# A change to a kernel

A Trainium2 kernel in raw Bass. Each change is traced through the code before it is run; then its result is given, and at the end why.

## The inputs

The reference program's inputs, by name, type and shape:

~~~text
L0_attn_hidden_states: float32 [2, 512, 512]
L0_attn_Wq: float32 [512, 4096]
L0_attn_bq: float32 [4096]
L0_attn_Wk: float32 [512, 4096]
L0_attn_bk: float32 [4096]
L0_attn_Wv: float32 [512, 4096]
L0_attn_bv: float32 [4096]
L0_attn_Wo: float32 [4096, 512]
L0_attn_bo: float32 [512]
L0_attn_gq: float32 [4096]
L0_attn_gk: float32 [4096]
L0_ffn_W_base: float32 [512, 512]
L0_ffn_b_base: float32 [512]
L0_ffn_W_gate: float32 [8, 512]
L0_ffn_W_thr: float32 [1, 512]
L0_ffn_b_thr: float32 [1]
L0_ffn_A: float32 [8, 16, 512]
L0_ffn_B: float32 [8, 512, 16]
~~~

## The kernel

This version passes the check below. Parts that the changes do not touch are left out, as marked.

~~~python
from contextlib import ExitStack
import concourse.bass as bass
from concourse import mybir
F32 = mybir.dt.float32
F32R = mybir.dt.float32r
F16 = mybir.dt.float16
ALU = mybir.AluOpType
ACT = mybir.ActivationFunctionType
AX = mybir.AxisListType
P = 128
def build(nc, x, w_qk, w_vo, tables, bo, w_base, w_in, b_t, b_base, b_thr, out):
    NT = x.shape[0]
    D = x.shape[2]
    C = D // P
    HEADS = w_qk.shape[0]
    INNER = HEADS * P
    PAIRS = HEADS // 2
    TB = NT // 2
    S = TB * P
    TOK = NT * P
    E = 8
    R = P // E
    IN = P + E + 1
    WIDE = 2 * P
    IN_STEP = w_in.shape[2]
# ... lines 26 to 31 left out
    ffn_top_scratch = nc.dram_tensor("ffn_top_scratch", [1, P, 4], F32, kind="Internal").ap()
    q_k_scratch = nc.dram_tensor("q_k_scratch", [HEADS, 2, P, 2, S], F32, kind="Internal").ap()
    with ExitStack() as ctx:
        def sb(name, shape, dt=F32, stack=ctx):
            return stack.enter_context(nc.sbuf_tensor(name, shape, dt))
# ... lines 37 to 39 left out
        SCORE, YB, VB, OB = 0, 4, 6, 7
        X_UP, W_UP, QK_UP, P_UP = 2.0 ** 9, 2.0 ** 14, 2.0 ** 9, 2.0 ** 14
        V_DOWN = 2.0 ** 15 / (D * W_UP * X_UP)
        Q_DOWN = 2.0 ** 14 / (D * W_UP * X_UP)
        O_DOWN = 0.5 / P_UP
# ... lines 45 to 60 left out
        wv_stage = sb("wv_stage", [P, C, 2 * P])
# ... lines 62 to 64 left out
        bt_hi = sb("bt_hi", [P, D], F16)
        bt_lo = sb("bt_lo", [P, D], F16)
# ... lines 67 to 109 left out
        with ExitStack() as a_only:
# ... lines 111 to 117 left out
            u_stage = sb("u_stage", [P, 2, 2 * D], F32, a_only)
# ... lines 119 to 126 left out
        oth = sb("oth", [P, 2, TOK], F16)
        otl = sb("otl", [P, 2, TOK], F16)
        o_t = sb("o_t", [P, 2, S])
        x_first = sb("x_first", [P, TB, S])
        with ExitStack() as v_only:
# ... lines 132 to 138 stand in the diff
        hw_lo = sb("hw_lo", [P, 2, S], F16)
        in_hi = sb("in_hi", [P, C, IN_STEP], F16)
        in_lo = sb("in_lo", [P, C, IN_STEP], F16)
        in_stage = sb("in_stage", [P, C, IN_STEP])
        bt_stage = sb("bt_stage", [P, D])
        ffn_tops = sb("ffn_tops", [P, P, 4])
        wo_hi = sb("wo_hi", [P, 2, 2, D], F16)
        wo_lo = sb("wo_lo", [P, 2, 2, D], F16)
        qk_in = sb("qk_in", [P, 4, 2, S])
        k_hi = sb("k_hi", [P, 2, S], F16)
        k_lo = sb("k_lo", [P, 2, S], F16)
        rms_row = sb("rms_row", [P, 2, TOK])
        def factors(b):
# ... lines 152 to 158 stand in the diff
                return x_first[:, t, :]
            return qk_in[:, 2:4, :, :].rearrange("p a w n -> p (a w) n")[:, t - TB, :]
        hw = rms_row[:, 0, :].rearrange("p (b n) -> p b n", b=2)
        bb = wv_stage[:, 0:2, :].rearrange("p a n -> p (a n)")
        g_e = sb("g_e", [P, NT, E])
# ... lines 164 to 166 left out
        ffn_top = sb("ffn_top", [P, 4])
        ffn_most = sb("ffn_most", [P, 4])
        ffn_by = sb("ffn_by", [P, 7])
        wb_up = sb("wb_up", [P, 1])
        bt_up = sb("bt_up", [P, 1])
# ... lines 172 to 209 left out
        wv_lo_ready = sem("wv_lo_ready")
# ... lines 211 to 220 left out
        inv_ready = sem("inv_ready")
# ... lines 222 to 264 left out
        w_low_ready = sem("w_low_ready")
# ... lines 266 to 281 left out
        wb_loaded = sem("wb_loaded")
        thr_loaded = sem("thr_loaded")
        x_first_loaded = sem("x_first_loaded")
# ... lines 285 to 287 left out
        ffn_top_ready = sem("ffn_top_ready")
        ffn_top_stored = sem("ffn_top_stored")
        ffn_tops_loaded = sem("ffn_tops_loaded")
        ffn_by_ready = sem("ffn_by_ready")
        ffn_hi_ready = sem("ffn_hi_ready")
        ffn_lo_ready = sem("ffn_lo_ready")
# ... lines 294 to 317 left out
        PARTS = 7
        FORMED = PAIRS // 2 - 2
# ... lines 320 to 345 left out
        def formed(c, odd, j):
            if j < 3:
                g = (2, 3, 3)[j]
                return j == 1, g, 4 * (c - 2) + g, 1 - odd
            g = (j - 3) // 2
            return j % 2 == 1, g, 4 * (c - 1) + g, odd
        block = ctx.enter_context(nc.Block())
        @block.sync
        def _(sp):
# ... lines 355 to 420 left out
            sp.dma_start(wv_stage[:, :, :].rearrange("p c n -> p (c n)"), w_vo[0]).then_inc(wv_loaded, 16)
# ... lines 422 to 433 left out
            sp.dma_start(tops_v[:, :], vo_top_scratch[0:1].broadcast_to([P, P])).then_inc(v_tops_loaded, 16)
# ... lines 435 to 448 left out
            sp.dma_start(tops_o[:, :], vo_top_scratch[1:2].broadcast_to([P, P])).then_inc(o_tops_loaded, 16)
            sp.wait_ge(wv_lo_ready, 2)
            sp.dma_start(wv_stage[:, :, :].rearrange("p c n -> p (c n)"), w_vo[1]).then_inc(wv_loaded, 16)
            for s in range(2, 4):
                load_qk(0, s)
            def load_wv(p):
                sp.wait_ge(wv_lo_ready, 2 * p + 4)
# ... lines 456 to 467 left out
            def step(p, s, first=False, weights=False, more=True):
                n = 4 * p + s
                if more:
                    sp.wait_ge(scores_ready, 4 * n + 4)
                    load_qk(p + 1, s)
                    if s == 1 and not first:
                        load_wo(p)
                    if s == 3 and weights:
                        load_wv(p)
                sp.wait_ge(high_ready, 4 * n + 4)
                sp.sem_inc(begun, 1)
                if not (first and s < 2):
                    sp.wait_ge(o_product, n - 1)
                    sp.sem_inc(begun, 1)
                sp.dma_start_transpose(pair_k[:, s % 2, 0].rearrange("p i k q -> p (i k) q"),
                                       pair_q[:, 0].rearrange("p i k -> p (i k)")).then_inc(high_turned, 16)
                sp.wait_ge(low_ready, 4 * n + 4)
                sp.sem_inc(begun, 1)
                sp.dma_start_transpose(pair_k[:, s % 2, 1].rearrange("p i k q -> p (i k) q"),
                                       pair_q[:, 1].rearrange("p i k -> p (i k)")).then_inc(low_turned, 16)
# ... lines 488 to 494 left out
            for s in range(4):
                step(1, s, weights=True)
# ... lines 497 to 500 left out
                    store_last(s)
                if s == 2:
                    sp.dma_start(in_stage[:, :, :], w_in).then_inc(in_loaded, 16)
                if s == 3:
                    sp.dma_start(bt_stage[:, :], b_t).then_inc(bt_loaded, 16)
# ... lines 506 to 511 stand in the diff
                    if j == 4:
                        sp.wait_ge(w_low_ready, PARTS * c)
                        load_both(c)
            for j in range(8):
                step(PAIRS - 4 + j // 4, j % 4)
                if j == 0:
                    sp.wait_ge(wv_lo_ready, 8)
# ... lines 519 to 545 stand in the diff
                sp.dma_start(x_again(t), x[t]).then_inc(x_reloaded, 16)
            for t, by, count in ((0, 1, 1), (1, 1, 2), (2, 0, 1), (3, 0, 2), (4, 1, 3), (5, 0, 3), (6, 0, 4),
                                 (7, 1, 4)):
                sp.wait_ge(out_ready[by], count)
                sp.dma_start(out[t], y[:, t, :]).then_inc(out_stored, 16)
            sp.wait_ge(out_stored, 16 * NT)
        @block.gpsimd
        def _(pool):
# ... lines 554 to 561 left out
            def inverse_root(dst, src, done):
                roots[0] += 1
                pool.wait_ge(var_ready, roots[0])
                pool.tensor_tensor(dst, src, minus_half[:, 0:src.shape[1]], ALU.pow).then_inc(done, 1)
            def ln_roots(stage, t, k):
                inverse_root(rstd[:, stage, t:t + k], var_eps[:, stage, t:t + k], rstd_ready)
# ... lines 568 to 646 left out
            def split_weights(hi_ready, lo_ready, count, lo, stage, hi, up, done):
                pool.wait_ge(hi_ready, count)
                pool.sem_inc(begun, 1)
                pool.tensor_scalar(stage, stage, up, 1.0, ALU.mult, ALU.mult).then_inc(w_scaled, 1)
                pool.wait_ge(w_scaled, done)
                pool.tensor_tensor(lo, stage, hi, ALU.subtract).then_inc(lo_ready, 1)
# ... lines 653 to 675 left out
            def add_squares(pos, done):
                par, g = BY_BATCH[pos]
                w, cols = g % 2, slice(g // 2 * S, (g // 2 + 1) * S)
                pool.wait_ge(acc_ready, done)
# ... lines 680 to 712 left out
            def split_o(s, n):
                sl, b = s % 2, s // 2
# ... lines 715 to 717 left out
                pool.tensor_copy(oth[:, sl, cols], o_t[:, sl, :]).then_inc(oth_ready, 1)
# ... lines 719 to 726 left out
            def form_c_and_b(b):
                pool.wait_ge(w_formed, PARTS * b + 2)
# ... lines 729 to 731 left out
            def form_e_and_f(b):
                pool.tensor_tensor(w_source(W_E), first_w[:, 0, :], second_w[:, 1, :], ALU.add).then_inc(w_formed, 1)
                pool.wait_ge(w_formed, PARTS * b + 4)
                pool.tensor_tensor(w_source(W_F), second_w[:, 0, :], first_w[:, 0, :],
                                   ALU.subtract).then_inc(w_formed, 1)
            def form_g(b):
                pool.wait_ge(w_formed, PARTS * b + 3)
# ... lines 739 to 741 left out
            def low_w(b, k):
                pool.wait_ge(w_high_ready, PARTS * b + k + 1)
                pool.tensor_tensor(flat(w_low(k)), w_source(k), flat(w_high(k)),
                                   ALU.subtract).then_inc(w_low_ready, 1)
# ... lines 746 to 752 left out
            def last_wv(k):
                def some():
                    c = 2 - 2 * k
                    split_weights(wv_hi_ready, wv_lo_ready, 9 + k, wv_lo[:, k, c:c + 2, :], wv_stage[:, c:c + 2, :],
                                  wv_hi[:, k, c:c + 2, :], v_up[:, :], 2 * PAIRS - 1 + k)
                return some
            def step(p, s, par, prepare=True, weights=True, values=False, part=None, early=None, late=None, more=0):
                n = 4 * p + s
                split_o((s - 2) % 4, n - 2)
                if early:
                    early()
                if prepare:
                    scale_k(p + s // 2, (s + 2) % 4)
                if weights:
                    if s == 0:
                        split_wo(p, par, 1, n - 2 if values else 2 * p + 4 + more)
                    if s == 1 and values:
                        split_wv(p + 1, 1 - par, 0, n - 2)
                    if s == 2 and values:
                        split_wv(p + 1, 1 - par, 2, n - 2)
                    if s == 3:
                        split_wo(p + 1, 1 - par, 0, n - 2 if values else 2 * p + 5 + more)
                if prepare:
                    low_k((s + 2) % 4, n + 2)
                if part:
                    begins, g, gi, slot = part
                    if not begins:
                        split_sums(g, gi)
                if late:
                    late()
            def building(c, j):
                def some():
                    if j == 0:
                        form_g(c - 1)
                    if j == 1:
                        low_w(c - 1, W_C)
                        low_w(c - 1, W_A)
                    if j == 2:
                        low_w(c - 1, W_E)
                        low_w(c - 1, W_B)
                    if j == 3:
                        low_w(c - 1, W_D)
                        low_w(c - 1, W_G)
                    if j == 5:
                        scale_first(c)
                    if j == 6:
                        form_c_and_b(c)
                    if j == 7:
                        form_e_and_f(c)
                return some
            def last_low_w(c):
                return lambda: low_w(c - 1, W_F)
            def two_pairs(c, odd, last=False):
                for j in range(8):
                    if last and j > 4:
                        part, late = formed(c, odd, j) if j < 7 else None, last_wv(j - 5) if j < 7 else None
                    else:
                        part, late = formed(c, odd, j), building(c, j)
                    step(2 * c + j // 4, j % 4, j // 4, part=part, early=last_low_w(c) if j == 4 else None, late=late,
                         more=2 if last and j == 7 else 0)
# ... lines 813 to 824 left out
            for s in range(4):
                step(1, s, 1, values=True, late=building(0, 4 + s))
            for j in range(8):
                step(2 + j // 4, j % 4, j // 4, values=j < 4, part=formed(1, 1, j) if j > 2 else None,
                     early=last_low_w(1) if j == 4 else None, late=building(1, j))
            with pool.Fori(1, FORMED // 2) as i:
# ... lines 831 to 854 stand in the diff
                pool.tensor_tensor(y[:, t, :], y[:, t, :], x_again(t), ALU.add).then_inc(out_ready[0], 1)
            ln_roots(1, 0, TB)
            ln_roots(2, 0, TB)
            ln_roots(1, TB, TB)
            ln_roots(2, TB, TB)
# ... lines 860 to 869 left out
        def _(act):
            def high_wa(h, slot):
                act.wait_ge(qk_up_ready, h + 1)
                for w in range(2):
                    act.activation(wa_hi[:, slot, w], wa_stage[:, slot, w], ACT.Copy,
                                   scale=qk_up[:, slot, w:w + 1]).then_inc(wa_hi_ready, 1)
            def norm_x(*tiles):
                for t in tiles:
                    act.wait_ge(nmr_ready, t // 2 + 1)
                    act.activation(y[:, t, :], y[:, t, :], ACT.Identity, bias=nmr[:, 0, t:t + 1],
                                   scale=rstd[:, 0, t:t + 1]).then_inc(x_normed[0], 1)
            def high_x(b):
                for t in range(TB * b, TB * b + TB):
                    act.wait_ge(x_turned, t + 1)
                    act.activation(xh[:, :, t * P:(t + 1) * P],
                                   ps[:, X[t], :].rearrange("p (c n) -> p c n", c=C), ACT.Copy,
                                   scale=X_UP).then_inc(xh_ready, 1)
# ... lines 887 to 895 left out
            def bias_columns(h, par):
                act.activation(q_k_bias[:, par, :], tab[:, 0:2, bass.ds(h, 1)].rearrange(
                    "p w a -> p (w a)"), ACT.Copy, scale=X_UP).then_inc(bias_ready, 1)
            def square(par, g, slot, count):
                w, b = g % 2, g // 2
                act.wait_ge(qk_product, count)
                act.activation(squares[:, par, w, b * S:(b + 1) * S], ps[:, 4 * par + g, :],
                               ACT.Square, bias=q_k_bias[:, par, w:w + 1],
                               scale=qk_down[:, slot, w:w + 1]).then_inc(sq_ready, 1)
            def query(par, g, slot):
# ... lines 906 to 908 left out
                act.activation(pair(qk_out[:, par, b, 1, :])[:, 0, :], ps[:, 4 * par + g, :], ACT.Identity,
                               bias=q_b[:, slot:slot + 1], scale=Q_DOWN).then_inc(q_hi_ready, 1)
# ... lines 911 to 956 left out
            def split_wv(pair, slot, c):
                act.activation(wv_hi[:, slot, c:c + 2, :], wv_stage[:, c:c + 2, :],
                               ACT.Copy, scale=v_up[:, :]).then_inc(wv_hi_ready, 1)
            def split_wo(pair, slot, h):
                act.activation(wo_hi[:, slot, h, :], wo_stage[:, h, :], ACT.Copy,
                               scale=o_up[:, :]).then_inc(wo_hi_ready, 1)
# ... lines 963 to 980 left out
            def evacuate_v(item, tile, bank, v=vh):
                act.wait_ge(v_product, item)
                act.activation(v[:, tile:tile + 2, :], ps[:, bank, :].rearrange("p (t n) -> p t n", t=2),
                               ACT.Copy, scale=V_DOWN).then_inc(vh_ready, 1)
            def high_k(s, m):
                act.wait_ge(qk_scaled, m + 1)
                act.activation(k_hi[:, s % 2, :], qk_in[:, s, 0, :], ACT.Copy).then_inc(qk_hi_ready, 1)
            def spread(b, bank):
                act.wait_ge(rms_spread, b + 1)
                act.activation(factors(b), ps[:, bank, :], ACT.Copy, scale=QK_UP).then_inc(rms_row_ready, 1)
# ... lines 991 to 995 left out
            def evacuate_o(h, s, n):
                act.wait_ge(o_product, n + 1)
                act.sem_inc(begun, 1)
                act.activation(o_t[:, s % 2, :], ps[:, OB, :], ACT.Identity, bias=tab[:, 4, bass.ds(h, 1)],
                               scale=O_DOWN).then_inc(o_t_ready, 1)
# ... lines 1001 to 1009 left out
            def square_left(stage, t, means):
                act.wait_ge(scores_ready, 16 * PAIRS)
                act.wait_ge(mean_ready, means)
                act.activation(xh[:, t % TB, :].bitcast(F32), x_again(t) if stage == 3 else y[:, t, :], ACT.Square,
                               bias=neg_mean[:, stage, t:t + 1],
                               accum_out=left_sq[:, stage, t:t + 1]).then_inc(left_ready, 1)
            def exponentials(n, sl, i):
                act.wait_ge(max_ready, 4 * n + i + 1)
                act.activation(ps[:, SCORE + i, :], ps[:, SCORE + i, :], ACT.Exp, bias=neg_max[:, sl, i:i + 1],
                               scale=-1.0, accum_out=row_sum[:, sl, i:i + 1]).then_inc(exp_ready, 1)
            def high_halves(n, sl, i, first=False):
                if i == 0:
                    act.wait_ge(inv_ready, n + 1)
                    if not first:
                        act.wait_ge(high_turned, 16 * n)
                act.activation(pair_q[:, 0, i, :], ps[:, SCORE + i, :], ACT.Identity,
                               scale=row_inv[:, sl, i:i + 1]).then_inc(high_ready, 1)
            def output(p, s):
                evacuate_o(2 * p + s % 2 - (0 if s >= 2 else 2), (s - 2) % 4, 4 * p + s - 2)
            def save_c(gi):
                act.wait_ge(v_part, PARTS * gi + 2)
                act.activation(c_s[:, :], WORK, ACT.Copy, scale=V_DOWN).then_inc(v_copied, 1)
            def copy_root():
                act.activation(WORK, ROOT, ACT.Copy).then_inc(v_copied, 1)
            def high_second(g, gi, slot, last):
                tile = first_tile(g) + 2 * last
                act.wait_ge(v_part, PARTS * gi + (7 if last else 4))
                act.activation(second_values(slot)[0][:, tile, :], WORK, ACT.Copy,
                               scale=V_DOWN).then_inc(k_high_ready, 1)
            def high_w(b, k):
                act.activation(w_high(k).rearrange("p c n -> p (c n)"), w_source(k),
                               ACT.Copy).then_inc(w_high_ready, 1)
            def evacuate_single(i, tile, v):
                act.wait_ge(v_product, 17 + i)
                act.activation(v[0][:, tile, :], WORK, ACT.Copy, scale=V_DOWN).then_inc(vh_ready, 1)
            def step(p, s, par, weights, value=None, prepare=True, between=None, part=None, build=None, alone=None):
                n = 4 * p + s
                sl = s % 2
                begins, g, gi, slot = part or (None, None, None, None)
                output(p, s)
                if between:
                    between()
                if begins is False:
                    act.wait_ge(k_low_ready, 2 * gi + 1)
                    copy_root()
                for i in range(TB):
                    exponentials(n, sl, i)
                if begins:
                    save_c(gi)
                if prepare:
                    high_k((s + 2) % 4, n + 2)
                if begins:
                    act.wait_ge(v_copied, 4 * gi + 1)
                    copy_root()
                if begins is False:
                    act.wait_ge(q_sum_ready, 2 * gi + 2)
                    copy_root()
                for i in range(TB):
                    high_halves(n, sl, i)
                if value:
                    bank, v = value
                    evacuate_v(n + 2, 2 * ((s + 1) % 4), bank, v)
                if part:
                    high_second(g, gi, slot, not begins)
                if alone is not None:
                    evacuate_single(*single(alone))
                weights()
                if build:
                    build()
            def building(c, j):
                b = c - 1
                def read(k):
                    if not isinstance(c, int) or c > 1:
                        act.wait_ge(v_part, 4 * PARTS * b - PARTS + k + 1)
                def some():
                    if j == 1:
                        act.wait_ge(w_formed, PARTS * b + PARTS)
                        read(W_E)
                        high_w(b, W_C)
                        high_w(b, W_A)
                        high_w(b, W_E)
                    if j == 2:
                        read(W_D)
                        high_w(b, W_B)
                        high_w(b, W_D)
                    if j == 3:
                        read(W_F)
                        high_w(b, W_G)
                        high_w(b, W_F)
                return some
            def first_steps():
# ... lines 1101 to 1123 left out
                evacuate_v(4, 6, YB)
# ... lines 1125 to 1152 left out
            def nothing():
                pass
            plain = (VB, vh)
            beside = (OB, second_values(0)[0])
            def wo_parts(p, par, s):
                return wo_part(p + 1, 1 - par, s - 2, 8 * p) if s > 1 else nothing
            def last_wv(k):
                def some():
# ... lines 1161 to 1166 stand in the diff
                    build = building(c, j) if j in (1, 2, 3) else last_wv(j - 4) if last and j in (4, 5) else None
                    step(p, s, par, wo_parts(p, par, s), part=formed(c, odd, j) if not last or j < 7 else None,
                         build=build, alone=0 if last and j == 7 else None)
            act.wait_ge(v_bias_ready, 1)
            first_steps()
            step(1, 0, 1, wv_part(2, 0, 0), plain)
            step(1, 1, 1, wv_part(2, 0, 2), plain)
            step(1, 2, 1, wo_parts(1, 1, 2), plain)
            step(1, 3, 1, wo_parts(1, 1, 3), plain)
            step(2, 0, 0, wv_part(3, 1, 0), plain)
            step(2, 1, 0, wv_part(3, 1, 2), plain, build=building(1, 1))
            for par in range(2):
                for b in range(2):
                    act.wait_ge(stored[par][b], 16 * PAIRS)
            step(2, 2, 0, wo_parts(2, 0, 2), plain, build=building(1, 2))
            step(2, 3, 0, wo_parts(2, 0, 3), beside, part=formed(1, 1, 3), build=building(1, 3))
            for s in range(4):
                step(3, s, 1, wo_parts(3, 1, s), beside if s < 3 else None, part=formed(1, 1, 4 + s))
            with act.Fori(1, FORMED // 2) as i:
# ... lines 1186 to 1206 stand in the diff
                act.wait_ge(z_ready[1], 2 * b + 2)
                for t in range(TB * b, TB * b + TB):
                    act.activation(y[:, t, :], y[:, t, :], ACT.Identity,
                                   bias=nmr[:, 1, t:t + 1]).then_inc(y_shifted, 1)
            def make_z(b):
                act.wait_ge(nmr_ready, 6 + 2 * b)
                for k in range(0, TB, 2):
# ... lines 1214 to 1216 left out
                    act.activation(z[:, k, :], y[:, t, :], ACT.Identity, bias=nmr[:, 2, t:t + 1],
                                   scale=rstd[:, 2, t:t + 1]).then_inc(z_ready[0], 1)
            def high_z(b, tiles):
                for t in (TB * b + k for k in tiles):
                    act.wait_ge(z_turned, t + 1)
                    act.activation(zh[:, :, t * P:(t + 1) * P],
                                   ps[:, Z[b][t % TB], :].rearrange("p (c n) -> p c n", c=C),
                                   ACT.Copy, scale=X_UP).then_inc(zh_ready, 1)
            def gate_exps(b):
                gb = slice(TB * b, TB * b + TB)
                act.wait_ge(gate_in, 2 * b + 1)
                act.activation(g_e[:, gb, :], g_e[:, gb, :], ACT.Exp, scale=ffn_by[:, 2:3]).then_inc(gate_exp, 1)
                act.wait_ge(gate_in, 2 * b + 2)
                act.activation(g_s[:, 1, gb], g_s[:, 0, gb], ACT.Exp, scale=-1.0).then_inc(gate_exp, 1)
            def high_hw(b):
                act.wait_ge(hw_turned, b + 1)
                act.activation(hw_hi[:, b, :], ps[:, HW[b], :], ACT.Copy, scale=H_DOWN).then_inc(hw_hi_ready, 1)
            def norm_ffn(t, count):
# ... lines 1235 to 1241 stand in the diff
            last_high(1)
            for t in range(TB - 1):
                square_left(2, t, TB + t + 1)
            square_left(1, TB, 2 * TB + 1)
            make_z(0)
# ... lines 1247 to 1269 left out
        def _(pe):
# ... lines 1271 to 1390 left out
            def scores(n, s, first=False):
                sl = s % 2
# ... lines 1393 to 1454 left out
            def one_tile(i, tile, v):
# ... lines 1456 to 1464 left out
                for c in range(C):
                    if c // 2 == i // 4:
                        k = (W_D, W_A)[c // 2]
                        weights = w_high(k)[:, c % 2], w_low(k)[:, c % 2]
                    else:
                        weights = wv_hi[:, i // 4, c], wv_lo[:, i // 4, c]
                    ins = three(WORK, (xh[:, c, cols], xl[:, c, cols]), weights, c == 0, c == C - 1)
                ins.then_inc(v_product, 1)
            def step(p, s, par, value=None, part=None, b=None, v=(vh, vl), ready=None, alone=None):
                n = 4 * p + s
                pe.wait_ge(qk_lo_ready, n + 1)
                scores(n, s)
                if part:
                    first_products(*part[0:3], b)
                if alone is not None:
                    one_tile(*single(alone))
                if value is not None:
                    if value == OB:
                        pe.wait_ge(o_t_ready, n - 1)
                    values(p, s, par, n, value)
                rows(p, s, par, n)
                if part:
                    last_products(*part[0:3], b)
                if value == OB:
                    pe.wait_ge(vl_ready, n + 2)
                if ready:
                    pe.wait_ge(*ready)
                attend(n - 1, (s - 1) % 2, (s - 1) % 4 // 2, v=v)
# ... lines 1493 to 1501 left out
            def two_pairs(c, odd, last=False):
                for j in range(8):
                    ends = last and j == 7
                    step(2 * c + j // 4, j % 4, j // 4, part=None if ends else formed(c, odd, j), b=c - 1,
                         v=attended(j, odd), ready=values_ready(c, j), alone=0 if ends else None)
# ... lines 1507 to 1673 left out
        def _(dve):
# ... lines 1675 to 1939 left out
            def scores_down(n, h, sl, b):
                dve.tensor_scalar(score_down[:, sl, :], rms[:, NT * b:NT * b + TB + 1], exp_scale[:, bass.ds(h, 1)],
                                  None, ALU.mult).then_inc(score_down_ready, 1)
            def low_wv(pair, c):
                dve.wait_ge(wv_hi_ready, 2 * pair + c // 2 + 1)
                dve.scalar_tensor_tensor(out=wv_lo[:, pair, c:c + 2, :], in0=wv_stage[:, c:c + 2, :], scalar=v_up[:, :],
                                         in1=wv_hi[:, pair, c:c + 2, :], op0=ALU.mult,
                                         op1=ALU.subtract).then_inc(wv_lo_ready, 1)
            def low_wo(h):
                dve.wait_ge(wo_hi_ready, h + 1)
                dve.scalar_tensor_tensor(out=wo_lo[:, 0, h, :], in0=wo_stage[:, h, :], scalar=o_up[:, :],
                                         in1=wo_hi[:, 0, h, :], op0=ALU.mult,
                                         op1=ALU.subtract).then_inc(wo_lo_ready, 1)
# ... lines 1953 to 1980 left out
            def split_v(item, tile, bank, v=(vh, vl)):
                dve.wait_ge(vh_ready, item)
                dve.scalar_tensor_tensor(out=v[1][:, tile:tile + 2, :],
                                         in0=ps[:, bank, :].rearrange("p (t n) -> p t n", t=2),
                                         scalar=V_DOWN, in1=v[0][:, tile:tile + 2, :], op0=ALU.mult,
                                         op1=ALU.subtract).then_inc(vl_ready, 1)
            def add_y(count, tile, bank, to=None):
                dve.wait_ge(y_product, count)
                to = tile if to is None else to
# ... lines 1990 to 2016 left out
            def maxima(n, sl):
                dve.wait_ge(score_down_ready, n + 1)
                dve.sem_inc(begun, 1)
                for i in range(TB):
                    dve.wait_ge(scores_ready, 4 * n + i + 1)
                    dve.tensor_scalar(ps[:, SCORE + i, :], ps[:, SCORE + i, :], score_down[:, sl, i:i + 1], None,
                                      ALU.mult, ALU.min, accum_out=neg_max[:, sl, i:i + 1]).then_inc(max_ready, 1)
            def inverses(n, sl):
                dve.wait_ge(exp_ready, 4 * n + 4)
                dve.reciprocal(row_rec[:, sl, :], row_sum[:, sl, :]).then_inc(rec_ready, 1)
                dve.wait_ge(rec_ready, n + 1)
                dve.tensor_scalar(row_inv[:, sl, :], row_rec[:, sl, :], P_UP, None,
                                  ALU.mult).then_inc(inv_ready, 1)
# ... lines 2030 to 2037 left out
            def add_rows(s, n, to=None):
                if to is not None:
                    for k in range(2):
                        add_y(2 * n - 5 + k, 2 * ((s + 1) % 4) + k, YB + k, to).then_inc(y_added, 1)
                else:
                    tiles = slice(2 * ((s + 1) % 4), 2 * ((s + 1) % 4) + 2)
                    dve.wait_ge(y_product, 2 * n - 4)
                    dve.scalar_tensor_tensor(out=y[:, tiles, :], in0=ps[:, YB:YB + 2, :], scalar=y_down[:, :],
                                             in1=y[:, tiles, :], op0=ALU.mult, op1=ALU.add).then_inc(y_added, 2)
            plain = (VB, (vh, vl))
            beside = (OB, second_values(0))
            def first_sums(gi):
                dve.wait_ge(v_part, PARTS * gi + 6)
# ... lines 2051 to 2056 left out
            def low_second(g, gi, slot, last):
                tile = first_tile(g) + 2 * last
                hi, lo = second_values(slot)
                dve.wait_ge(k_high_ready, 2 * gi + last + 1)
                dve.scalar_tensor_tensor(out=lo[:, tile, :], in0=WORK, scalar=V_DOWN, in1=hi[:, tile, :],
# ... lines 2062 to 2066 left out
            def step(p, s, par, value=None, rows=True, down=True, to=None, part=None, alone=None):
                n = 4 * p + s
                sl = s % 2
                begins, g, gi, slot = part or (None, None, None, None)
                maxima(n, sl)
# ... lines 2072 to 2077 stand in the diff
                    bank, v = value
                    split_v(n + 2, 2 * ((s + 1) % 4), bank, v)
                if part:
# ... lines 2081 to 2088 stand in the diff
            inverses(0, 0)
            for i in range(TB):
                if i == TB - 1:
                    dve.wait_ge(qk_product, 8 * PAIRS)
                low_halves(0, 0, i, True)
            dve.wait_ge(stored[1][1], 16 * (PAIRS - 1))
            store_k(1, 1, 3, 8 * PAIRS)
            split_v(1, 0, VB)
            low_wv(1, 0)
            maxima(1, 1)
            inverses(1, 1)
            mean_squares(1, YB + 1)
            split_v(2, 2, YB)
            for i in range(TB):
                low_halves(1, 1, i)
            low_wv(1, 2)
            split_v(3, 4, VB)
            first_keys(1, YB + 1)
# ... lines 2107 to 2119 stand in the diff
            dve.wait_ge(y_set, 16)
            add_rows(3, 3, NT - 1)
            def largest_of_last(k, loaded, count, weights):
                dve.wait_ge(loaded, count)
                dve.tensor_reduce(ffn_top[:, k:k + 1], weights, AX.X, ALU.max,
# ... lines 2125 to 2147 stand in the diff
                dve.tensor_scalar(ffn_by[:, 4:5], ffn_most[:, 0:1], ffn_most[:, 1:2], LEAST, ALU.max, ALU.max)
                link(dve.tensor_scalar(ffn_by[:, 0:1], ffn_most[:, 2:3], LEAST, 1.0 / W_UP, ALU.max, ALU.mult))
                dve.reciprocal(ffn_by[:, 1:2], ffn_by[:, 0:1])
                dve.tensor_scalar(ffn_by[:, 2:3], ffn_by[:, 0:1], 1.0 / X_UP, None, ALU.mult)
                link(dve.tensor_scalar(ffn_by[:, 3:4], ffn_most[:, 3:4], ffn_by[:, 0:1], 1.0 / (X_UP * H_DOWN * W_UP),
                                       ALU.mult, ALU.mult))
                link(dve.tensor_scalar(ffn_by[:, 5:6], ffn_by[:, 4:5], 1.0 / (X_UP * W_UP), ffn_by[:, 3:4],
                                       ALU.mult, ALU.max))
                link(dve.reciprocal(ffn_by[:, 6:7], ffn_by[:, 5:6]))
# ... lines 2157 to 2169 stand in the diff
                if t < TB:
                    dve.wait_ge(x_first_loaded, 16 * TB)
                else:
                    dve.wait_ge(x_reloaded, 16 * TB)
                dve.scalar_tensor_tensor(out=y[:, t, :], in0=y[:, t, :], scalar=rstd[:, 1, t:t + 1],
                                         in1=x_again(t), op0=ALU.mult, op1=ALU.add,
                                         accum_out=total[:, 2, t:t + 1]).then_inc(x_added, 1)
            def add_all_x(b, between):
                for t in range(TB * b, TB * b + TB):
# ... lines 2179 to 2182 left out
                    if t == TB * b or t == TB * b + 2:
                        between((t - TB * b) // 2)
# ... lines 2185 to 2202 left out
            def over_experts(b, k):
                return g_s[:, k, TB * b:TB * b + TB].unsqueeze(2).broadcast_to([P, TB, E])
# ... lines 2205 to 2245 left out
            def add_ffn(t):
                dve.wait_ge(y_shifted, t + 1)
                dve.wait_ge(ffn_normed, t + 1)
                dve.tensor_tensor(y[:, t, :], y[:, t, :], x_again(t), ALU.add).then_inc(out_ready[1], 1)
# ... lines 2250 to 2253 left out
            add_y(added + 1, 6, YB).then_inc(y_added, 1)
# ... lines 2255 to 2268 left out
            add_y(added, 7, YB + 1).then_inc(y_added, 1)
# ... lines 2270 to 2361 left out
def kernel(L0_attn_hidden_states, L0_attn_Wq, L0_attn_bq, L0_attn_Wk, L0_attn_bk, L0_attn_Wv, L0_attn_bv,
# ... lines 2363 to 2368 left out
    D, C = x.shape[-1], x.shape[-1] // P
# ... lines 2370 to 2373 left out
    def chunks(w):
# ... lines 2375 to 2404 left out
~~~

## The check

Each version is built for the chip and then run in the instruction-level simulator with its race detector on. The run must end, and the outputs must be finite and agree with the reference within bounds. A version can fail by a data race, a semaphore race, a deadlock, NaN or inf, wrong values, a read of memory that it has not written, or a refusal by the build. The simulator fills memory that was never written with NaN and refuses most reads of bytes that still belong to an earlier tile. The race detector takes semaphore waits and drains, with what follows from them, as order. Queue order serves between TensorE's matmuls and transposes, except in the row-tile case below; on another engine it does not order a compute instruction's write after an earlier compute instruction's read, whatever the distance. It also counts as data races, when nothing orders them, two engines on one PSUM bank and 32-partition quadrant, reads included; two matmuls from different row tiles of one tiling mode into one bank and quadrant; and two Pool instructions in which different Q7 cores both read or both write the same 16 partitions, the cores being counted from each operand's start partition. A wait on an engine's compute instruction covers its earlier compute instructions. Most reads of SBUF or PSUM bytes last written under another tensor's name are refused, padding included.

## Change 1, to the kernel above

~~~diff
--- before.py
+++ after.py
@@ -132,7 +132,7 @@
             v_b = sb("v_b", [P, 2, 2, NT, 2 * P], F16, v_only)
             w_form_b = sb("w_form_b", [P, 3, 2, 2, 2 * P], F16, v_only)
             c_s = sb("c_s", [P, 2 * P], F32, v_only)
-        sb("where_queries_lie", [P, 2048])
+        wb_stage = sb("wb_stage", [P, C, D])
         wb_hi = sb("wb_hi", [P, C, D], F16)
         wb_lo = sb("wb_lo", [P, C, D], F16)
         hw_hi = sb("hw_hi", [P, 2, S], F16)
@@ -152,7 +152,6 @@
             return rms_row[:, 0, b * S:(b + 1) * S]
         def pair(ap):
             return ap.bitcast(F16).rearrange("p (w n) -> p w n", w=2)
-        wb_stage = x_first[:, :, :]
         z = qk_in[:, 0:2, :, :].rearrange("p a w n -> p (a w) n")
         def x_again(t):
             if t < TB:
@@ -506,6 +505,8 @@
             for par in range(2):
                 for b in range(2):
                     sp.wait_ge(stored[par][b], 16 * PAIRS)
+            for k in (0, 2):
+                sp.dma_start(wb_stage[:, k:k + 2, :], w_base[:, k:k + 2, :]).then_inc(wb_loaded, 16)
             with sp.Fori(1, FORMED) as c:
                 for j in range(8):
                     step(2 * c + j // 4, j % 4)
@@ -519,27 +520,22 @@
                     for pair, c in ((PAIRS - 2, 2), (PAIRS - 1, 0)):
                         sp.dma_start(wv_stage[:, c:c + 2, :].rearrange("p c n -> p (c n)"),
                                      w_vo[pair, :, 2 * P * c:2 * P * (c + 2)]).then_inc(wv_loaded, 16)
-                if j == 4:
-                    sp.wait_ge(w_low_ready, PARTS * FORMED)
-                    for k in (0, 2):
-                        sp.dma_start(wb_stage[:, k:k + 2, :], w_base[:, k:k + 2, :]).then_inc(wb_loaded, 16)
+                if j == 1:
+                    sp.wait_ge(ffn_top_ready, 4)
+                    sp.dma_start(ffn_top_scratch[0], ffn_top[:, :]).then_inc(ffn_top_stored, 16)
+                if j == 2:
+                    sp.wait_ge(ffn_top_stored, 16)
+                    sp.dma_start(ffn_tops[:, :, :], ffn_top_scratch.broadcast_to([P, P, 4])).then_inc(ffn_tops_loaded, 16)
+            sp.wait_ge(w_low_ready, PARTS * FORMED)
             for s in range(4):
                 step(PAIRS - 2, s)
-                if s == 1:
-                    sp.wait_ge(ffn_top_ready, 4)
-                    sp.dma_start(ffn_top_scratch[0], ffn_top[:, :]).then_inc(ffn_top_stored, 16)
-                if s == 2:
-                    sp.wait_ge(ffn_top_stored, 16)
-                    sp.dma_start(ffn_tops[:, :, :], ffn_top_scratch.broadcast_to([P, P, 4])).then_inc(ffn_tops_loaded, 16)
+                sp.dma_start(x_again(s), x[s]).then_inc(x_first_loaded, 16)
             sp.dma_start(thr_bias[:, :], b_thr).then_inc(thr_loaded, 16)
             step(PAIRS - 1, 0, more=False)
             step(PAIRS - 1, 1, more=False)
             sp.wait_ge(wv_lo_ready, 10)
             sp.dma_start(bb, b_base).then_inc(bb_loaded, 16)
             step(PAIRS - 1, 2, more=False)
-            sp.wait_ge(ffn_lo_ready, C)
-            for t in range(TB):
-                sp.dma_start(x_again(t), x[t]).then_inc(x_first_loaded, 16)
             step(PAIRS - 1, 3, more=False)
             sp.wait_ge(scores_ready, 16 * PAIRS)
             for t in range(TB, NT):
@@ -831,24 +827,21 @@
                 two_pairs(2 * i, 0)
                 two_pairs(2 * i + 1, 1)
             two_pairs(FORMED, 0, last=True)
-            for s in range(4):
-                step(PAIRS - 2, s, 0, more=2)
-            step(PAIRS - 1, 0, 1, more=2)
-            step(PAIRS - 1, 1, 1, weights=False)
-            def low_base(c):
-                split_weights(ffn_hi_ready, ffn_lo_ready, c + 1, wb_lo[:, c, :], wb_stage[:, c, :],
-                              wb_hi[:, c, :], wb_up[:, :], 2 * PAIRS + 5 + c)
-            low_base(0)
-            low_base(1)
+            def low_base(c, done):
+                return lambda: split_weights(ffn_hi_ready, ffn_lo_ready, c + 1, wb_lo[:, c, :], wb_stage[:, c, :],
+                                             wb_hi[:, c, :], wb_up[:, :], done)
+            def low_others(k, done):
+                lo, stage, hi, up = ((bt_lo[:, :], bt_stage[:, :], bt_hi[:, :], bt_up[:, :]),
+                                     (in_lo[:, :, 0:IN], in_stage[:, :, 0:IN], in_hi[:, :, 0:IN], ffn_by[:, 1:2]))[k]
+                return lambda: split_weights(ffn_hi_ready, ffn_lo_ready, C + 1 + k, lo, stage, hi, up, done)
+            step(PAIRS - 2, 0, 0, more=2, late=low_base(0, 2 * PAIRS + 3))
+            step(PAIRS - 2, 1, 0, late=low_base(1, 2 * PAIRS + 4))
+            step(PAIRS - 2, 2, 0, late=low_base(2, 2 * PAIRS + 5))
+            step(PAIRS - 2, 3, 0, more=5, late=low_base(3, 2 * PAIRS + 7))
+            step(PAIRS - 1, 0, 1, more=6, late=low_others(0, 2 * PAIRS + 9))
+            step(PAIRS - 1, 1, 1, weights=False, late=low_others(1, 2 * PAIRS + 10))
             step(PAIRS - 1, 2, 1, prepare=False, weights=False)
-            low_base(2)
-            low_base(3)
             step(PAIRS - 1, 3, 1, prepare=False, weights=False)
-            pool.wait_ge(inv_ready, 4 * PAIRS)
-            split_weights(ffn_hi_ready, ffn_lo_ready, C + 1, bt_lo[:, :], bt_stage[:, :], bt_hi[:, :],
-                          bt_up[:, :], 2 * PAIRS + 9)
-            split_weights(ffn_hi_ready, ffn_lo_ready, C + 2, in_lo[:, :, 0:IN], in_stage[:, :, 0:IN],
-                          in_hi[:, :, 0:IN], ffn_by[:, 1:2], 2 * PAIRS + 10)
             def add_ffn(t):
                 pool.wait_ge(y_shifted, t + 1)
                 pool.wait_ge(ffn_normed, t + 1)
@@ -1161,6 +1154,17 @@
                     act.wait_ge(wv_loaded, 16 * 6)
                     split_wv(PAIRS - 2 + k, k, 2 - 2 * k)
                 return some
+            def high_base(*chunks):
+                def some():
+                    act.wait_ge(ffn_by_ready, 1)
+                    for c in chunks:
+                        act.activation(wb_hi[:, c, :], wb_stage[:, c, :], ACT.Copy,
+                                       scale=wb_up[:, :]).then_inc(ffn_hi_ready, 1)
+                return some
+            def high_others():
+                act.activation(bt_hi[:, :], bt_stage[:, :], ACT.Copy, scale=bt_up[:, :]).then_inc(ffn_hi_ready, 1)
+                act.activation(in_hi[:, :, 0:IN], in_stage[:, :, 0:IN], ACT.Copy,
+                               scale=ffn_by[:, 1:2]).then_inc(ffn_hi_ready, 1)
             def two_pairs(c, odd, last=False):
                 for j in range(8):
                     p, s, par = 2 * c + j // 4, j % 4, j // 4
@@ -1186,21 +1190,11 @@
                 two_pairs(2 * i, 0)
                 two_pairs(2 * i + 1, 1)
             two_pairs(FORMED, 0, last=True)
+            after = (high_base(0, 1), high_base(2, 3), None, high_others)
             for s in range(4):
-                step(PAIRS - 2, s, 0, wo_parts(PAIRS - 2, 0, s), alone=s + 1)
-            def high_base(*chunks):
-                def some():
-                    act.wait_ge(ffn_by_ready, 1)
-                    for c in chunks:
-                        act.activation(wb_hi[:, c, :], wb_stage[:, c, :], ACT.Copy,
-                                       scale=wb_up[:, :]).then_inc(ffn_hi_ready, 1)
-                return some
-            def high_others():
-                act.activation(bt_hi[:, :], bt_stage[:, :], ACT.Copy, scale=bt_up[:, :]).then_inc(ffn_hi_ready, 1)
-                act.activation(in_hi[:, :, 0:IN], in_stage[:, :, 0:IN], ACT.Copy,
-                               scale=ffn_by[:, 1:2]).then_inc(ffn_hi_ready, 1)
-            step(PAIRS - 1, 0, 1, high_base(0, 1), alone=5)
-            step(PAIRS - 1, 1, 1, high_base(2, 3), alone=6)
+                step(PAIRS - 2, s, 0, wo_parts(PAIRS - 2, 0, s), alone=s + 1, build=after[s])
+            step(PAIRS - 1, 0, 1, nothing, alone=5)
+            step(PAIRS - 1, 1, 1, nothing, alone=6)
             step(PAIRS - 1, 2, 1, nothing, prepare=False, alone=7)
             def shift(b):
                 act.wait_ge(nmr_ready, 5 + 2 * b)
@@ -1235,7 +1229,7 @@
                 act.wait_ge(nmr_ready, count)
                 act.activation(x_again(t), x_again(t), ACT.Identity, bias=nmr[:, 3, t:t + 1],
                                scale=rstd[:, 3, t:t + 1]).then_inc(ffn_normed, 1)
-            step(PAIRS - 1, 3, 1, nothing, prepare=False, between=high_others)
+            step(PAIRS - 1, 3, 1, nothing, prepare=False)
             for t in range(TB):
                 square_left(1, t, t + 1)
             last_high(0)
@@ -2072,6 +2066,8 @@
                 if begins is False:
                     first_sums(gi)
                 inverses(n, sl)
+                if down:
+                    scores_down(n + 1, 2 * p + (s + 1) % 2 + (2 if s == 3 else 0), 1 - sl, (s + 1) % 4 // 2)
                 for i in range(TB):
                     low_halves(n, sl, i)
                 if value:
@@ -2081,8 +2077,6 @@
                     low_second(g, gi, slot, not begins)
                 if alone is not None:
                     split_single(*single(alone))
-                if down:
-                    scores_down(n + 1, 2 * p + (s + 1) % 2 + (2 if s == 3 else 0), 1 - sl, (s + 1) % 4 // 2)
                 if rows:
                     add_rows(s, n, to)
             maxima(0, 0)
@@ -2107,13 +2101,13 @@
             dve.wait_ge(rms_ready, 2)
             scores_down(2, 0, 0, 1)
             first_low_k(1)
+            maxima(2, 0)
             low_wo(0)
-            maxima(2, 0)
-            low_wo(1)
             inverses(2, 0)
-            split_v(4, 6, YB)
             for i in range(TB):
                 low_halves(2, 0, i)
+            split_v(4, 6, YB)
+            low_wo(1)
             scores_down(3, 1, 1, 1)
             step(0, 3, 0, plain, rows=False)
             dve.wait_ge(y_down_ready, 1)
@@ -2125,23 +2119,6 @@
                                   apply_absolute_value=True).then_inc(ffn_top_ready, 1)
             def largest_of_base(k):
                 largest_of_last(k, wb_loaded, 32, wb_stage[:, 2 * k:2 * k + 2, :].rearrange("p c n -> p (c n)"))
-            def two_pairs(c, odd, more=None):
-                for j in range(8):
-                    ends = more and j == 7
-                    step(2 * c + j // 4, j % 4, j // 4, part=None if ends else formed(c, odd, j), alone=0 if ends else None)
-                    if more and j > 5:
-                        more(j - 6)
-            for s in range(4):
-                step(1, s, 1, plain, to=NT - 1 if s < 3 else None)
-            for s in range(3):
-                step(2, s, 0, plain)
-            step(2, 3, 0, beside, part=formed(1, 1, 3))
-            for s in range(4):
-                step(3, s, 1, beside if s < 3 else None, part=formed(1, 1, 4 + s))
-            with dve.Fori(1, FORMED // 2) as i:
-                two_pairs(2 * i, 0)
-                two_pairs(2 * i + 1, 1)
-            two_pairs(FORMED, 0, largest_of_base)
             def last_factors():
                 dve.wait_ge(ffn_tops_loaded, 16)
                 link(dve.tensor_reduce(ffn_most[:, :], ffn_tops[:, :, :].rearrange("p q w -> p w q"), AX.X, ALU.max))
@@ -2157,13 +2134,31 @@
                 link(dve.tensor_scalar(wb_up[:, :], ffn_by[:, 6:7], 1.0 / X_UP, None, ALU.mult))
                 dve.tensor_scalar(bt_up[:, :], ffn_by[:, 6:7], ffn_by[:, 0:1], 1.0 / (X_UP * H_DOWN),
                                   ALU.mult, ALU.mult).then_inc(ffn_by_ready, 1)
-            step(PAIRS - 2, 0, 0, alone=1)
+            def two_pairs(c, odd, more=None):
+                for j in range(8):
+                    ends = more and j == 7
+                    step(2 * c + j // 4, j % 4, j // 4, part=None if ends else formed(c, odd, j), alone=0 if ends else None)
+                    if more and j == 4:
+                        more()
+            for s in range(4):
+                step(1, s, 1, plain, to=NT - 1 if s < 3 else None)
+            for s in range(3):
+                step(2, s, 0, plain)
+            step(2, 3, 0, beside, part=formed(1, 1, 3))
+            largest_of_base(0)
+            step(3, 0, 1, beside, part=formed(1, 1, 4))
+            largest_of_base(1)
+            step(3, 1, 1, beside, part=formed(1, 1, 5))
             largest_of_last(2, in_loaded, 16, in_stage[:, :, :].rearrange("p c n -> p (c n)"))
-            step(PAIRS - 2, 1, 0, alone=2)
+            step(3, 2, 1, beside, part=formed(1, 1, 6))
             largest_of_last(3, bt_loaded, 16, bt_stage[:, :])
-            step(PAIRS - 2, 2, 0, alone=3)
-            step(PAIRS - 2, 3, 0, alone=4)
-            last_factors()
+            step(3, 3, 1, part=formed(1, 1, 7))
+            with dve.Fori(1, FORMED // 2) as i:
+                two_pairs(2 * i, 0)
+                two_pairs(2 * i + 1, 1)
+            two_pairs(FORMED, 0, last_factors)
+            for s in range(4):
+                step(PAIRS - 2, s, 0, alone=s + 1)
             step(PAIRS - 1, 0, 1, alone=5)
             step(PAIRS - 1, 1, 1, alone=6)
             def add_x(t):
~~~

### Trace

1. The hunks, in order.
- Allocation: the 8192-byte pad `sb("where_queries_lie", [P, 2048])` becomes `wb_stage`, `[P, C, D]` F32. The old alias of `wb_stage` onto `x_first` goes.
- SP: both `w_base` loads (`wb_loaded`) move ahead of the `Fori`. The `ffn_top` store and `ffn_tops` load move to j==1 and j==2 of the eight steps of pairs PAIRS-4 and PAIRS-3. The x loads into `x_first` move to steps of pair PAIRS-2, after `w_low_ready`.
- Pool: the low halves of base, bt and in move into steps, with new `w_scaled` counts. A wait on `inv_ready` goes.
- ACT: `high_base` and `high_others` move to PAIRS-2 steps 0, 1 and 3.
- DVE: `scores_down` moves before `low_halves`. Step (0,2) is reordered. The four largest-value reductions move to pairs 2 and 3, and `last_factors` to j==4 of the last `two_pairs`.

2. Sizes. The code uses chunks 0..3 and banks of S = 512, so C = 4, D = 512, NT = 8. `wb_stage` takes 4*512*4 = 8192 bytes, the same as the pad of 2048*4. The space total and all later addresses are unchanged.

3. What else lies at that address? `with ExitStack() as v_only:` allocates `v_b` (2*2*8*256*2 = 16384 bytes), `w_form_b` (6144) and `c_s` (1024), then closes. The next `sb` call is the changed one. Leaving the context frees the three, so the next allocations take those bytes again: `wb_stage` at offsets 0 to 8192 from where `v_b` starts, `wb_hi` 8192 to 12288, `wb_lo` 12288 to 16384. The new `wb_stage` therefore covers the whole of `v_b[:, 0]`. The pad was never accessed, so it kept that half of `v_b` clear of everything.

4. Is that half of `v_b` live while `wb_stage` is? The body of `second_values` is left out, but its results are hi and lo tensors indexed by tile, with two slots. `v_b`, `[P, 2, 2, NT, 2 * P]` F16, has that shape: two slots, two halves, NT tiles of 256. Whichever leading index is the slot, bytes 0 to 8192 hold hi values of slot 0. `beside = (OB, second_values(0)[0])` in ACT is first used in `step(2, 3, 0, ... beside, ...)`: `evacuate_v` writes tiles 0 and 1 there. `c_s`, freed with it, is written in the loop by `save_c`, so the freed names are indeed used inside the block.

5. Last use. `formed` gives slot `odd` for j >= 3. With c = FORMED = PAIRS//2 - 2 and odd = 0 the slot is 0, and these values belong to pair 2*FORMED + 3 = PAIRS - 1. Slot 0 stays in use up to the last attention product. That matches the pad's size: only the second half of `v_b` was shared, with `wb_hi` and `wb_lo`.

6. When is `wb_stage` written and read now? SP waits `stored[par][b]` >= 16 * PAIRS after its step(1, 3), then issues both loads. DVE reads with `largest_of_base(0)` after step(2, 3), behind `wb_loaded` >= 32. ACT reads with `high_base(0, 1)` after step(PAIRS - 2, 0), and Pool reads and rewrites it in `low_base`. Between load and ACT read, pair 3's values and every even-c group of `formed` go through slot 0.

7. Is there an order between the SP load and ACT's write of slot 0? ACT also waits `stored` before its step(2, 2), but that only orders both after the stores. SP's load waits on nothing that ACT does at step(2, 3). ACT's printed path to `evacuate_v` waits on `v_product`, `inv_ready`, `high_turned` and the like, none on `wb_loaded`. `high_turned` comes from transposes issued later by SP, but the Trainium skill's DMA page says completion is not FIFO per issuing engine, so whether those cover the load is left open. DVE's first `wb_loaded` wait follows its step(2, 3). No direct wait for the load stands between the DMA write and the ACT write of the same bytes.

8. Even with an order, contents would fail. If ACT writes after the load, DVE's reduction over `wb_stage` meets bytes last written as `v_b`, which the check refuses. If the load lands later, PE attends on w_base bits. That fault comes after the conflicting writes.

9. `wb_hi` moved earlier too. ACT's `high_base(0, 1)` closes step(PAIRS - 2, 0), where PE runs `attend(n - 1)` for pair PAIRS - 3, whose values lie in slot 1. ACT's `output` in that step waits only for `o_product` n - 1, the product before. If the first index of `v_b` is the slot, those are `wb_hi`'s bytes, so a second conflict is possible. The left-out `second_values` bears on it.

10. Pool counts. PAIRS-2 step 0: `split_wo` 2*PAIRS+2, base 0 at +3, base 1 at +4, base 2 at +5. Step 3: 2*(PAIRS-2)+5+5 = +6, then base 3 at +7. PAIRS-1 step 0: 2*(PAIRS-1)+4+6 = +8, then +9 and +10. Consecutive, so closed. `ffn_hi_ready` runs 4 base, bt, in, matching C+1 and C+2.

11. Deadlock? SP at j==1 needs `ffn_top_ready` 4, all raised by DVE in pairs 2 and 3. SP loads `ffn_tops` at j==2, and DVE needs it after j==4. `in_stage` and `bt_stage` load during SP's early steps. No cycle appears.

12. `scores_down` before `low_halves` writes slot 1-sl, last read by `maxima(n - 1)`. `exp_ready` 4n+4, waited in `inverses(n)`, follows on `max_ready` of step n, and waits on that DVE semaphore cover the earlier reads. Closed.

13. `x_first` loads follow `sp.wait_ge(w_low_ready, PARTS * FORMED)`, the wait that the old `wb_stage` load in the same bytes used. Base splitting no longer touches `x_first`, so removing the `ffn_lo_ready` wait is harmless.

14. Weighing. The counts and waits of the moved work hold. The new tensor sits on live bytes of `v_b`. The first fault met is likely the pair of writes with no direct wait between them: the `w_base` DMA and ACT's evacuation of pair 3's values at step(2, 3). The refused read of bytes under another name follows it. The remaining doubt is the unseen body of `second_values`. The forecast is a data race.

Verdict before the run: it fails with a data race (chance of passing: 12 in 100).

### Result

The version read memory that it had not written, or went out of bounds.

~~~text
RuntimeError: Attempt to read data for sbuf tensor wb_stage (id: 83) accessed memory that's potentially conflicting with
  - v_b (line 36, 
~~~

## Trying a fix

Steps 3 to 8 found this fault: the message names `wb_stage`, which took the pad's 8192 bytes, and `v_b`, whose later writes share them; its rest is cut. The repair needs early bytes for the maxima, released before step(2, 3), and later bytes for the splits. Step 9's possible conflict is closed too.

~~~diff
--- before.py
+++ after.py
@@ -133,5 +133,5 @@
             w_form_b = sb("w_form_b", [P, 3, 2, 2, 2 * P], F16, v_only)
             c_s = sb("c_s", [P, 2 * P], F32, v_only)
-        wb_stage = sb("wb_stage", [P, C, D])
+        wb_first = sb("wb_first", [P, C, D])
         wb_hi = sb("wb_hi", [P, C, D], F16)
         wb_lo = sb("wb_lo", [P, C, D], F16)
@@ -153,4 +153,5 @@
         def pair(ap):
             return ap.bitcast(F16).rearrange("p (w n) -> p w n", w=2)
+        wb_stage = x_first[:, :, :]
         z = qk_in[:, 0:2, :, :].rearrange("p a w n -> p (a w) n")
         def x_again(t):
@@ -507,5 +508,5 @@
                     sp.wait_ge(stored[par][b], 16 * PAIRS)
             for k in (0, 2):
-                sp.dma_start(wb_stage[:, k:k + 2, :], w_base[:, k:k + 2, :]).then_inc(wb_loaded, 16)
+                sp.dma_start(wb_first[:, k:k + 2, :], w_base[:, k:k + 2, :]).then_inc(wb_loaded, 16)
             with sp.Fori(1, FORMED) as c:
                 for j in range(8):
@@ -527,8 +528,10 @@
                     sp.wait_ge(ffn_top_stored, 16)
                     sp.dma_start(ffn_tops[:, :, :], ffn_top_scratch.broadcast_to([P, P, 4])).then_inc(ffn_tops_loaded, 16)
-            sp.wait_ge(w_low_ready, PARTS * FORMED)
+                if j == 4:
+                    sp.wait_ge(w_low_ready, PARTS * FORMED)
+                    for k in (0, 2):
+                        sp.dma_start(wb_stage[:, k:k + 2, :], w_base[:, k:k + 2, :]).then_inc(wb_loaded, 16)
             for s in range(4):
                 step(PAIRS - 2, s)
-                sp.dma_start(x_again(s), x[s]).then_inc(x_first_loaded, 16)
             sp.dma_start(thr_bias[:, :], b_thr).then_inc(thr_loaded, 16)
             step(PAIRS - 1, 0, more=False)
@@ -537,4 +540,7 @@
             sp.dma_start(bb, b_base).then_inc(bb_loaded, 16)
             step(PAIRS - 1, 2, more=False)
+            sp.wait_ge(ffn_lo_ready, C)
+            for t in range(TB):
+                sp.dma_start(x_again(t), x[t]).then_inc(x_first_loaded, 16)
             step(PAIRS - 1, 3, more=False)
             sp.wait_ge(scores_ready, 16 * PAIRS)
@@ -1158,4 +1164,6 @@
                 def some():
                     act.wait_ge(ffn_by_ready, 1)
+                    act.wait_ge(wb_loaded, 64)
+                    act.wait_ge(o_product, 4 * PAIRS - 8)
                     for c in chunks:
                         act.activation(wb_hi[:, c, :], wb_stage[:, c, :], ACT.Copy,
@@ -1184,4 +1192,5 @@
                     act.wait_ge(stored[par][b], 16 * PAIRS)
             step(2, 2, 0, wo_parts(2, 0, 2), plain, build=building(1, 2))
+            act.wait_ge(ffn_top_ready, 2)
             step(2, 3, 0, wo_parts(2, 0, 3), beside, part=formed(1, 1, 3), build=building(1, 3))
             for s in range(4):
@@ -2119,5 +2128,5 @@
                                   apply_absolute_value=True).then_inc(ffn_top_ready, 1)
             def largest_of_base(k):
-                largest_of_last(k, wb_loaded, 32, wb_stage[:, 2 * k:2 * k + 2, :].rearrange("p c n -> p (c n)"))
+                largest_of_last(k, wb_loaded, 32, wb_first[:, 2 * k:2 * k + 2, :].rearrange("p c n -> p (c n)"))
             def last_factors():
                 dve.wait_ge(ffn_tops_loaded, 16)
@@ -2145,8 +2154,8 @@
             for s in range(3):
                 step(2, s, 0, plain)
+            largest_of_base(0)
+            largest_of_base(1)
             step(2, 3, 0, beside, part=formed(1, 1, 3))
-            largest_of_base(0)
             step(3, 0, 1, beside, part=formed(1, 1, 4))
-            largest_of_base(1)
             step(3, 1, 1, beside, part=formed(1, 1, 5))
             largest_of_last(2, in_loaded, 16, in_stage[:, :, :].rearrange("p c n -> p (c n)"))
~~~

`wb_first` is loaded and reduced before ACT, behind `ffn_top_ready` 2, writes slot 0; DVE's own writes there follow `vh_ready`. The second load reuses `x_first` behind `w_low_ready`, and the x loads wait for all four low halves. The space total stays. `wb_loaded` reaches 64. The main risk is left-out layout: `in_hi` is now written before the last `one_tile`, and may lie on a part of `w_form_b` still read there. Chance of passing: 57 in 100.

The patched version passed the check.

The run confirms that the maxima through `wb_first`, released by `ffn_top_ready` 2, and the splits through `x_first` pass the check; the patched version was not run on a chip. It cures the fault. It costs a second load of `w_base`, returns the x loads to their old place, and makes ACT wait for two reductions before step(2, 3). The `o_product` wait was not tested alone, so it is not proven needed. By the printed sizes `in_hi` does start inside the last third of `w_form_b`, 20480 bytes from where `v_b` starts. The feared conflict over those bytes did not show, and the lines that say which products still read them are left out.

## Why change 1 failed

The rule that decides the case comes from the check: most reads of bytes last written under another tensor's name are refused. Before the change the pad over these bytes was never accessed, and the weights were staged in `x_first` only after `w_low_ready`.

ACT's evacuation at step(2, 3) precedes `largest_of_base(0)`, so that read is the likely one refused; the message does not name the instruction. Later reads fail too, because `two_pairs(FORMED, 0, ...)` refills slot 0 before `high_base`. A chip would be harmed: by the code, `high_base` and `low_base` would take value bits for weights.

The trace in hindsight. Steps 3 to 6 found the overlap and step 8 named the refused read. Step 14 ranked wrongly, with step 8's "That fault comes after the conflicting writes": it assumed that the DMA and ACT writes would be reported before the read. No run shows that pair reported.

The printed code favoured the read. `vh_ready`, waited for in `split_v`, puts ACT's slot-0 write before DVE's `largest_of_base(0)`. Should the load land after that write, `two_pairs(FORMED, 0, ...)` still overwrites slot 0 before `high_base` reads it. A bad read therefore comes whichever way the writes fall.

Step 9's possible second conflict, `wb_hi` over slot 1 at step(PAIRS - 2, 0), is ordered in the patched version: `high_base` waits for `o_product` 4 * PAIRS - 8, which covers the last product of pair PAIRS - 3. Whether it was a fault in the failing version was not run.

To carry over. When an unused pad becomes a real tensor, work out in bytes which closed allocation it covers and follow that allocation's late writes. If the overwritten bytes are then read under the new name on every schedule, check whether the writes are ordered before choosing the first fault.
